# A change to a kernel

A Trainium2 kernel in Tile. Each change is traced through the code before it is run; then its result is given, and at the end why.

## The inputs

The reference program's inputs, by name, type and shape:

~~~text
x: float32 [8, 100, 512]
ctx_1024: float32 [8, 722, 512]
L0_attn_Wi: float32 [512, 512]
L0_attn_bi: float32 [512]
L0_attn_Wg: float32 [512, 512]
L0_attn_bg: float32 [512]
L0_attn_Wo: float32 [512, 512]
L0_attn_bo: float32 [512]
L0_xattn_gamma_media: float32 [512]
L0_xattn_beta_media: float32 [512]
L0_xattn_gamma_lat: float32 [512]
L0_xattn_beta_lat: float32 [512]
L0_xattn_Wq: float32 [512, 1024]
L0_xattn_bq: float32 [1024]
L0_xattn_Wkv: float32 [512, 2048]
L0_xattn_bkv: float32 [2048]
L0_xattn_Wo: float32 [1024, 512]
L0_xattn_bo: float32 [512]
L0_ffn_Wr: float32 [512, 8]
L0_ffn_br: float32 [8]
L0_ffn_W1: float32 [8, 512, 2048]
L0_ffn_W2: float32 [8, 2048, 512]
~~~

## The kernel

This version passes the check below.

~~~python
from contextlib import ExitStack
import concourse.bass as bass
import concourse.tile as tile
from concourse import mybir
from concourse.masks import make_identity
from concourse._compat import with_exitstack
F32 = mybir.dt.float32
FR = mybir.dt.float32r
F16 = mybir.dt.float16
I32 = mybir.dt.int32
U32 = mybir.dt.uint32
AF = mybir.ActivationFunctionType
ALU = mybir.AluOpType
AX = mybir.AxisListType
PSUM = bass.MemoryType.PSUM
DRAM = bass.MemoryType.DRAM
P = 128
B, TQ, D = 8, 100, 512
NT = B * TQ
KD = D // P
M = 722
S = M + TQ
NKT = 7
H, DH = 8, 128
INNER = H * DH
NE, FF = 8, 2048
EPS = 1e-5
SCALE = DH ** -0.5
ROWS = H * TQ
class Kern:
    def __init__(self, ctx, tc, io):
        self.tc, self.nc, self.io = tc, tc.nc, io
        nc = tc.nc
        self.const = ctx.enter_context(tc.tile_pool(name="const", bufs=1))
        self.dram = ctx.enter_context(tc.tile_pool(name="scratch", bufs=1, space=DRAM))
        self.ps = ctx.enter_context(tc.tile_pool(name="ps", bufs=2, space=PSUM))
        self.small = ctx.enter_context(tc.tile_pool(name="small", bufs=4))
        self.ident = self.const.tile([P, P], F32, name="ident")
        make_identity(nc, self.ident)
        self.nw = 0
        self.mhalf = self.const.tile([P, 8], F32, name="mhalf")
        nc.gpsimd.memset(self.mhalf, -0.5)
    def pools(self, st):
        return lambda n, bufs, side="left": st.enter_context(
            self.tc.tile_pool(name=n, bufs=bufs, side=side, reuse_waits="tile"))
    def big(self, name):
        return self.ps.tile([P, 2, 512], F32, tag="big", name=name)
    def acc(self, name):
        return self.ps.tile([P, 512], F32, tag="acc", name=name)
    def tr(self, name):
        return self.ps.tile([P, 4, P], F32, tag="tr", name=name)
    def split(self, hi, lo, src):
        self.nc.scalar.copy(hi, src)
        self.nc.vector.tensor_tensor(lo, src, hi.bitcast(F32), ALU.subtract)
    def mm3(self, out, pairs):
        n = len(pairs)
        for i, ((ah, al), (bh, bl)) in enumerate(pairs):
            self.nc.tensor.matmul(out, al, bh, start=(i == 0), stop=False)
            self.nc.tensor.matmul(out, ah, bl, start=False, stop=False)
            self.nc.tensor.matmul(out, ah, bh, start=False, stop=(i == n - 1))
    def rows_bcast(self, pool, src, n, parts, name):
        t = pool.tile([parts, n], F32, name=name)
        self.nc.scalar.dma_start(t, src.rearrange("(o n) -> o n", o=1).to_broadcast([parts, n]))
        return t
    def rstd(self, out, var, n, parts):
        self.nc.vector.tensor_scalar(out, var, EPS, None, ALU.add)
        self.nc.gpsimd.tensor_tensor(out, out, self.mhalf[:parts, :n], ALU.pow)
    def stats(self, mv, src, parts):
        st = self.small.tile([P, 6], F32, tag="st", name="st")
        self.nc.vector.bn_stats(st[:parts], src)
        self.nc.vector.bn_aggr(mv, st[:parts])
    def norm(self, out, src, parts, act=False):
        mv = self.small.tile([P, 2], F32, tag="mv", name="mv")[:parts]
        r = self.small.tile([P, 1], F32, tag="r", name="r")[:parts]
        self.stats(mv, src, parts)
        self.rstd(r, mv[:, 1:2], 1, parts)
        if act:
            self.nc.vector.scalar_tensor_tensor(mv[:, 0:1], mv[:, 0:1], -1.0, r, ALU.mult, ALU.mult)
            self.nc.scalar.activation(out, src, AF.Identity, bias=mv[:, 0:1], scale=r)
        else:
            self.nc.vector.tensor_scalar(out, src, mv[:, 0:1], r, ALU.subtract, ALU.mult)
    def norm_affine(self, out, src, g, b, parts):
        mv = self.small.tile([P, 2], F32, tag="mv", name="mv")[:parts]
        r = self.small.tile([P, 1], F32, tag="r", name="r")[:parts]
        self.stats(mv, src, parts)
        self.rstd(r, mv[:, 1:2], 1, parts)
        self.nc.vector.scalar_tensor_tensor(out, src, mv[:, 0:1], g, ALU.subtract, ALU.mult)
        self.nc.vector.scalar_tensor_tensor(out, out, r, b, ALU.mult, ALU.add)
    def transpose_split(self, hi, lo, src, parts, name):
        t = self.tr(name)
        for k in range(KD):
            self.nc.tensor.transpose(t[:, k, :parts], src[:, k * P:(k + 1) * P], self.ident[:parts, :parts])
        self.split(hi, lo, t[:, :, :parts])
    def weight(self, raws, splits, src, name):
        i = self.nw
        self.nw += 1
        raw = raws[i % len(raws)].tile([P, 4, 512], F32, tag="wraw", name=name + "_raw")
        self.nc.sync.dma_start(raw, src)
        sp = splits[i % len(splits)]
        hi = sp.tile([P, 4, 512], FR, tag="whi", name=name + "_hi")
        lo = sp.tile([P, 4, 512], FR, tag="wlo", name=name + "_lo")
        self.split(hi, lo, raw)
        return hi, lo
    def phase_ab(self):
        nc, tc, io = self.nc, self.tc, self.io
        self.x1d = self.dram.tile([B, TQ, D], F32, name="x1d")
        self.lnd = self.dram.tile([2, B, TQ, D], F32, name="lnd")
        self.lntd = self.dram.tile([2, B, P, KD, TQ], F32, name="lntd")
        self.qpd = [self.dram.tile([P, KD, 4, ROWS], F32, name=f"qpd{i}") for i in range(2)]
        with ExitStack() as st:
            pool = self.pools(st)
            wp, one, t2, a2 = pool("abw", 3), pool("ab1", 1), pool("abt", 3), pool("a2", 2, "right")
            ast = st.enter_context(ExitStack())
            wa = self.pools(ast)("wa", 1, "right")
            def col(src, n, name):
                t = one.tile([P, n], F32, name=name)
                nc.scalar.dma_start(t, src.rearrange("(t p) -> p t", p=P), allow_slow_non_contiguous=True)
                return t
            def piece(w, et, name):
                raw = wp.tile([P, KD, 256], F32, tag="wraw", name=name + "_raw")
                nc.sync.dma_start(raw, io[w][:, et * 256:(et + 1) * 256].rearrange("(k p) e -> p k e", p=P))
                t = [wa.tile([P, KD, 256], FR, name=f"{name}_{i}") for i in range(2)]
                nc.scalar.copy(t[0], raw)
                (nc.vector if et else nc.gpsimd).tensor_tensor(t[1], raw, t[0].bitcast(F32), ALU.subtract)
                return t
            def weight(src, name):
                hi = wp.tile([P, 4, 512], FR, tag="whi", name=name + "_hi")
                lo = wp.tile([P, 4, 512], FR, tag="wlo", name=name + "_lo")
                for i in range(2):
                    raw = wp.tile([P, 2, 512], F32, tag="wraw", name=f"{name}_raw{i}")
                    k = slice(2 * i, 2 * i + 2)
                    nc.sync.dma_start(raw, src[:, k, :])
                    self.split(hi[:, k, :], lo[:, k, :], raw)
                return hi, lo
            xnT = [one.tile([P, KD, NT], FR, tag=f"T{i}", name=f"xnT{i}") for i in range(2)]
            def load_x(p):
                x = a2.tile([TQ, 2, D], F32, tag="x", name=f"x{p}")
                nc.sync.dma_start(x, io["x"][2 * p:2 * p + 2].rearrange("b t d -> t b d"))
                return x
            def norm_x(p, x):
                for j in range(2):
                    b = 2 * p + j
                    xn = a2.tile([TQ, D], F32, tag="xn", name=f"xn{b}")
                    self.norm(xn, x[:, j, :], TQ, act=True)
                    c = slice(b * TQ, (b + 1) * TQ)
                    self.transpose_split(xnT[0][:, :, c], xnT[1][:, :, c], xn, TQ, f"xnp{b}")
            xs = [load_x(0), load_x(1)]
            bg, bi = col(io["bg"], 4, "bg"), col(io["bi"], 4, "bi")
            norm_x(0, xs[0])
            wg = [piece("WgT", 0, "wg0")]
            wi = [piece("WiT", 0, "wi0")]
            norm_x(1, xs[1])
            wg.append(piece("WgT", 1, "wg1"))
            wi.append(piece("WiT", 1, "wi1"))
            xs = [load_x(2), load_x(3)]
            bq = col(io["bq"], H, "bq")
            bo = self.rows_bcast(one, io["bo"], D, TQ, "bo")
            gl = self.rows_bcast(one, io["gl"], D, TQ, "gl")
            bl = self.rows_bcast(one, io["bl"], D, TQ, "bl")
            wo = weight(io["WoT"].rearrange("(k p) e -> p k e", p=P), "wo")
            hT = [[t2.tile([P, 2, NT], FR, tag=f"h{i}", name=f"hT{i}_{p}") for i in range(2)] for p in range(2)]
            def gates(hf, et):
                c = slice(hf * 400, hf * 400 + 400)
                e = slice(et % 2 * P, (et % 2 + 1) * P)
                pt = self.big(f"ug{hf}{et}")
                for i, w in ((1, wg[et // 2]), (0, wi[et // 2])):
                    self.mm3(pt[:, i, :400], [((w[0][:, k, e], w[1][:, k, e]), (xnT[0][:, k, c], xnT[1][:, k, c])) for k in range(KD)])
                g = a2.tile([P, 2, 400], F32, tag="g", name=f"g{hf}{et}")
                g, u = g[:, 0, :], g[:, 1, :]
                nc.scalar.activation(g, pt[:, 1, :400], AF.Sigmoid, bias=bg[:, et:et + 1])
                nc.vector.tensor_scalar(u, g, -1.0, 1.0, ALU.mult, ALU.add)
                nc.vector.scalar_tensor_tensor(u, pt[:, 0, :400], bi[:, et:et + 1], u, ALU.add, ALU.mult)
                nc.vector.memset(g.rearrange("p (b t) -> p b t", t=TQ)[:, :, 0:1], 0.0)
                h = a2.tile([P, 400], F32, tag="h", name=f"h{hf}{et}")
                nc.vector.tensor_tensor_scan(h, g, u, 0.0, ALU.mult, ALU.add)
                t = hT[et // 2]
                self.split(t[0][:, et % 2, c], t[1][:, et % 2, c], h)
            lnT = []
            def latents(b):
                if not lnT:
                    lnT.extend(one.tile([P, KD, NT], FR, tag=f"T{i}", name=f"lnT{i}") for i in range(2))
                c = slice(b * TQ, (b + 1) * TQ)
                x = a2.tile([TQ, D], F32, tag="xr", name=f"xr{b}")
                nc.sync.dma_start(x, io["x"][b])
                nc.gpsimd.tensor_tensor(x, x, bo, ALU.add)
                o = self.acc(f"o{b}")
                self.mm3(o[:TQ], [((hT[k // 2][0][:, k % 2, c], hT[k // 2][1][:, k % 2, c]), (wo[0][:, k, :], wo[1][:, k, :])) for k in range(KD)])
                nc.vector.tensor_tensor(x, x, o[:TQ], ALU.add)
                nc.sync.dma_start(self.x1d[b], x)
                y = a2.tile([TQ, D], F32, tag="y", name=f"lat{b}")
                self.norm(y, x, TQ, act=True)
                self.norm_affine(y, y, gl, bl, TQ)
                return y
            def latents2(b, y):
                c = slice(b * TQ, (b + 1) * TQ)
                self.transpose_split(lnT[0][:, :, c], lnT[1][:, :, c], y, TQ, f"lnp{b}")
                t0 = a2.tile([TQ, D], FR, tag="ln0", bufs=1, name=f"ln0_{b}")
                t1 = a2.tile([TQ, D], FR, tag="ln1", bufs=1, name=f"ln1_{b}")
                nc.scalar.copy(t0, y)
                nc.gpsimd.tensor_tensor(t1, y, t0.bitcast(F32), ALU.subtract)
                for i, t in ((0, t0), (1, t1)):
                    nc.sync.dma_start(self.lnd[i, b], t.bitcast(F32))
                    nc.sync.dma_start(self.lntd[i, b], lnT[i][:, :, c].bitcast(F32))
            wqk = {}
            qTs = {}
            def qk_weights(hh):
                cw = slice(hh * 512, hh * 512 + 512)
                wqk[hh] = (weight(io["Wq"][:, cw].rearrange("(k p) e -> p k e", p=P), f"wq{hh}"),
                           weight(io["WkT"][cw, :].rearrange("(h p) d -> p h d", p=P), f"wk{hh}"))
            def q_heads(hp, hf):
                if hf == 0:
                    qTs[hp] = [t2.tile([P, 2, NT], FR, tag=f"h{i}", name=f"qT{i}_{hp}") for i in range(2)]
                c = slice(hf * 400, hf * 400 + 400)
                w = wqk[hp // 2][0]
                pt = self.big(f"q{hp}_{hf}")
                for j in range(2):
                    e = slice((2 * hp + j) % 4 * P, ((2 * hp + j) % 4 + 1) * P)
                    self.mm3(pt[:, j, :400], [((w[0][:, k, e], w[1][:, k, e]), (lnT[0][:, k, c], lnT[1][:, k, c])) for k in range(KD)])
                for j in range(2):
                    h = 2 * hp + j
                    nc.scalar.activation(qTs[hp][0][:, j, c], pt[:, j, :400], AF.Identity, bias=bq[:, h:h + 1])
                    nc.vector.scalar_tensor_tensor(qTs[hp][1][:, j, c], pt[:, j, :400], bq[:, h:h + 1], qTs[hp][0][:, j, c].bitcast(F32), ALU.add, ALU.subtract)
            def q_keys(hp, hf):
                c = slice(hf * 400, hf * 400 + 400)
                w, q = wqk[hp // 2][1], qTs[hp]
                for dt in range(KD):
                    d = slice(dt * P, (dt + 1) * P)
                    pt = self.big(f"qp{hp}{dt}{hf}")
                    stg = sp.tile([P, 4, 2, TQ], F32, tag="s", name=f"stg{hp}{dt}{hf}")
                    for j in range(2):
                        h = (2 * hp + j) % 4
                        self.mm3(pt[:, j, :400], [((w[0][:, h, d], w[1][:, h, d]), (q[0][:, j, c], q[1][:, j, c]))])
                    for j in range(2):
                        eng = nc.scalar.copy if j else nc.vector.tensor_copy
                        eng(stg[:, :, j, :], pt[:, j, :400].rearrange("p (b q) -> p b q", q=TQ))
                    nc.sync.dma_start(self.qpd[hf][:, dt, :, hp * 200:(hp + 1) * 200], stg.rearrange("p b j q -> p b (j q)"))
            gates(0, 0)
            gates(0, 1)
            norm_x(2, xs[0])
            gates(0, 2)
            norm_x(3, xs[1])
            gates(0, 3)
            ys = {}
            for b in range(4):
                gates(1, b)
                if b > 1:
                    latents2(b - 2, ys[b - 2])
                ys[b] = latents(b)
            ast.close()
            sp = self.pools(ast)("stg", 5, "right")
            qk_weights(0)
            ys[4] = latents(4)
            latents2(2, ys[2])
            ys[5] = latents(5)
            latents2(3, ys[3])
            q_heads(0, 0)
            ys[6] = latents(6)
            latents2(4, ys[4])
            ys[7] = latents(7)
            q_heads(1, 0)
            latents2(5, ys[5])
            q_keys(0, 0)
            latents2(6, ys[6])
            q_keys(1, 0)
            latents2(7, ys[7])
            q_heads(0, 1)
            q_heads(1, 1)
            q_keys(0, 1)
            qk_weights(1)
            q_heads(2, 0)
            q_keys(1, 1)
            q_heads(2, 1)
            q_keys(2, 0)
            q_heads(3, 0)
            q_keys(2, 1)
            q_heads(3, 1)
            q_keys(3, 0)
            q_keys(3, 1)
    def phase_c(self):
        nc, tc, io = self.nc, self.tc, self.io
        self.otd = [self.dram.tile([P, KD, 4, ROWS], F32, name=f"otd{i}") for i in range(2)]
        with ExitStack() as st:
            pool = self.pools(st)
            rawp, xta, qp = pool("craw", 8, "right"), pool("cxta", 1, "right"), pool("cq", 3, "right")
            xtb, two, xnp, one = pool("cxtb", 1), pool("c2", 2), pool("cxn", 9), pool("c1", 1)
            self.init_slots(one)
            gm = self.rows_bcast(one, io["gm"], D, P, "gm")
            bm = self.rows_bcast(one, io["bm"], D, P, "bm")
            groups = [(0, (128, 128)), (256, (128, 128)), (512, (128, 128, 32))]
            raws, xts, xns = {}, {}, {}
            def load(b):
                xts[b] = [(xtb if b % 2 else xta).tile([P, KD, S], FR, tag=f"xt{i}", name=f"xt{i}_{b}") for i in range(2)]
                for i in range(2):
                    nc.sync.dma_start(xts[b][i][:, :, M:].bitcast(F32), self.lntd[i, b])
                for kt in range(6):
                    n = min(P, M - kt * P)
                    raws[b, kt] = rawp.tile([P, D], F32, tag="raw", name=f"raw{b}_{kt}")
                    nc.sync.dma_start(raws[b, kt][:n], io["ctx"][b, kt * P:kt * P + n, :])
            def prep(b, kt):
                n = min(P, M - kt * P)
                x = raws[b, kt][:n]
                self.norm_affine(x, x, gm[:n], bm[:n], n)
                c = slice(kt * P, kt * P + n)
                self.transpose_split(xts[b][0][:, :, c], xts[b][1][:, :, c], x, n, f"xp{b}_{kt}")
            def keys(b, kt):
                t = [xnp.tile([P, D], FR, tag=f"xn{i}", name=f"xn{i}_{b}_{kt}") for i in range(2)]
                xns[b, kt] = t
                if kt < 6:
                    n = min(P, M - kt * P)
                    self.split(t[0][:n], t[1][:n], raws.pop((b, kt))[:n])
                for i in range(2):
                    if kt == 5:
                        nc.sync.dma_start(t[i][M - 5 * P:].bitcast(F32), self.lnd[i, b, :6 * P - M])
                    if kt == 6:
                        nc.sync.dma_start(t[i][:S - 6 * P].bitcast(F32), self.lnd[i, b, 6 * P - M:])
            def queries(u):
                b, (r0, rows) = u // 3, groups[u % 3]
                n = sum(rows)
                raw = qp.tile([P, KD, 288], F32, tag="qraw", bufs=2, name=f"qraw{u}")
                nc.sync.dma_start(raw[:, :, :n], self.qpd[b // 4][:, :, b % 4, r0:r0 + n])
                t = [qp.tile([P, KD, 288], FR, tag=f"q{i}", name=f"q{i}_{u}") for i in range(2)]
                self.split(t[0][:, :, :n], t[1][:, :, :n], raw[:, :, :n])
                return t
            def scores(u, q):
                b, (r0, rows) = u // 3, groups[u % 3]
                xt = xts[b]
                at = [two.tile([P, NKT, 288], FR, tag=f"at{i}", name=f"at{i}_{u}") for i in range(2)]
                o = 0
                for j, n in enumerate(rows):
                    c = slice(o, o + n)
                    sp = self.big(f"s{u}_{j}")
                    for i, (k0, k1) in enumerate(((0, 512), (512, S))):
                        self.mm3(sp[:n, i, :k1 - k0], [((q[0][:, k, c], q[1][:, k, c]), (xt[0][:, k, k0:k1], xt[1][:, k, k0:k1])) for k in range(KD)])
                    sv = sp.rearrange("p a c -> p (a c)")[:n, :S]
                    mx = self.small.tile([P, 1], F32, tag="mx", name="mx")[:n]
                    sm = self.small.tile([P, 1], F32, tag="sm", name="sm")[:n]
                    nc.vector.tensor_reduce(mx, sv, AX.X, ALU.max)
                    nc.vector.tensor_scalar(mx, mx, -SCALE, None, ALU.mult)
                    a = two.tile([P, S], F32, tag="a", name=f"a{u}_{j}")
                    nc.scalar.activation(a[:n], sv, AF.Exp, bias=mx, scale=SCALE, accum_out=sm)
                    nc.vector.reciprocal(sm, sm)
                    nc.scalar.mul(a[:n], a[:n], sm)
                    for k0, k1 in ((0, 4), (4, 6), (6, 7)):
                        t = self.tr(f"at{u}_{j}_{k0}")
                        kp = min(P, S - k0 * P)
                        for k in range(k0, k1):
                            nc.tensor.transpose(t[:kp, k - k0, :n], a[:n, k * P:k * P + kp], self.ident[:n, :n])
                        self.split(at[0][:kp, k0:k1, c], at[1][:kp, k0:k1, c], t[:kp, :k1 - k0, :n])
                    o += n
                return at
            def values(u, at):
                b, (r0, rows) = u // 3, groups[u % 3]
                n = sum(rows)
                ot = two.tile([P, KD, 288], F32, tag="ot", name=f"ot{u}")
                for dt in range(KD):
                    d = slice(dt * P, (dt + 1) * P)
                    o = self.acc(f"o{u}_{dt}")
                    pairs = []
                    for kt in range(NKT):
                        kp = min(P, S - kt * P)
                        x = xns[b, kt]
                        pairs.append(((x[0][:kp, d], x[1][:kp, d]), (at[0][:kp, kt, :n], at[1][:kp, kt, :n])))
                    self.mm3(o[:, :n], pairs)
                    (nc.scalar.copy if dt % 2 else nc.vector.tensor_copy)(ot[:, dt, :n], o[:, :n])
                nc.sync.dma_start(self.otd[b // 4][:, :, b % 4, r0:r0 + n], ot[:, :, :n])
            load(0)
            for kt in range(6):
                prep(0, kt)
            q = queries(0)
            for kt in range(7):
                keys(0, kt)
            last = None
            for u in range(3 * B):
                b = u // 3
                at = scores(u, q)
                self.fill_slots(u)
                if u + 1 < 3 * B:
                    q = queries(u + 1)
                if u % 3 == 0 and b + 1 < B:
                    load(b + 1)
                if b + 1 < B:
                    prep(b + 1, u % 3 * 2)
                    prep(b + 1, u % 3 * 2 + 1)
                if last is not None:
                    values(*last)
                if u % 3 == 0 and b:
                    for kt in range(7):
                        keys(b, kt)
                last = (u, at)
            values(*last)
    def init_slots(self, one):
        nc = self.nc
        W, NO = D + 4, 6
        self.xsd = self.dram.tile([NE * P, W], F32, name="xsd")
        self.xod = self.dram.tile([NO * P, W], F32, name="xod")
        empty = one.tile([P, W], F32, name="empty")
        nc.gpsimd.memset(empty, 0.0)
        nc.gpsimd.memset(empty[:, D + 2:D + 3].bitcast(U32), 4 * NT)
        self.empty = empty
    def fill_slots(self, i):
        if i < NE:
            self.nc.sync.dma_start(self.xsd[i * P:(i + 1) * P, :], self.empty)
        elif i < NE + 6:
            self.nc.sync.dma_start(self.xod[(i - NE) * P:(i - NE + 1) * P, :], self.empty)
    def phase_de(self):
        nc, tc, io = self.nc, self.tc, self.io
        NO, W = 6, D + 4
        self.x2d = self.dram.tile([NT, D], F32, name="x2d")
        with ExitStack() as st:
            pool = self.pools(st)
            raws, splits = [], []
            for i in range(4):
                raws.append(pool(f"er{i}", 1))
                splits.append(pool(f"es{i}", 1))
            one = pool("e1", 1)
            self.nw = 0
            eo = one.tile([1, NO], I32, name="eo")
            nov = one.tile([1, 1], I32, name="nov")
            xs = one.tile([TQ, B, W], F32, name="xs")
            slot = one.tile([TQ, B], U32, name="slot")
            self.oslot = one.tile([TQ, B], U32, name="oslot")
            wp = (raws, splits)
            more = st.enter_context(ExitStack())
            self.dense(wp, xs, slot, eo, nov, more)
            self.experts(wp, xs, slot, eo, nov)
    def dense(self, wp, xs, slot, eo, nov, more):
        nc, tc, io = self.nc, self.tc, self.io
        W, NO = D + 4, 6
        with ExitStack() as st:
            pool = self.pools(st)
            op = self.pools(more)("dop", 2, "right")
            d1, two, small = pool("d1", 1), pool("d2", 2), self.small
            def loads(hf, hp):
                raw = op.tile([P, KD, 4, 200], F32, tag="oraw", name=f"oraw{hf}{hp}")
                nc.sync.dma_start(raw, self.otd[hf][:, :, :, hp * 200:(hp + 1) * 200])
                return raw
            def value_weight(i):
                return self.weight(*wp, io["Wv"][:, i * 512:(i + 1) * 512].rearrange("(k p) e -> p k e", p=P), f"wv{i}")
            def out_weight(i):
                return self.weight(*wp, io["Wox"][i * 512:(i + 1) * 512, :].rearrange("(h p) d -> p h d", p=P), f"wox{i}")
            raws = {(0, 0): loads(0, 0)}
            wv, wo = [value_weight(0)], []
            bv = d1.tile([P, H], F32, name="bv")
            nc.sync.dma_start(bv, io["bv"].rearrange("(t p) -> p t", p=P), allow_slow_non_contiguous=True)
            wr = d1.tile([P, KD, NE], F32, name="wr")
            nc.sync.dma_start(wr, io["Wr"].rearrange("(k p) e -> p k e", p=P), allow_slow_non_contiguous=True)
            box = self.rows_bcast(d1, io["box"], D, TQ, "box")
            br = self.rows_bcast(d1, io["br"], NE, TQ, "br")
            iot = d1.tile([TQ, NE], F32, name="iot")
            nc.gpsimd.iota(iot, [[1, NE]], base=0, channel_multiplier=0, allow_small_or_imprecise_dtypes=True)
            tok = d1.tile([TQ, B], U32, name="tok")
            nc.gpsimd.iota(tok, [[TQ, B]], base=0, channel_multiplier=1)
            for i in (1, 2):
                nc.gpsimd.tensor_copy(xs[:, :, D + i].bitcast(U32), tok)
            nc.gpsimd.memset(xs[:, :, D + 3], 0.0)
            tri = d1.tile([TQ, TQ], F16, name="tri")
            ones = d1.tile([TQ, TQ], F16, name="ones")
            nc.gpsimd.memset(ones, 1.0)
            nc.gpsimd.affine_select(tri, ones, [[1, TQ]], ALU.is_ge, 0.0, base=0, channel_multiplier=-1)
            oh = d1.tile([TQ, B, NE], F16, name="oh")
            cum = d1.tile([TQ, B + 1, NE], F16, name="cum")
            nc.vector.memset(cum[:, 0, :], 0.0)
            t8 = lambda n, dt=F32: d1.tile([TQ, 8], dt, name=n)
            eid, rank = t8("eid"), t8("rank")
            ovs = {}
            V = nc.vector
            def values(hf, h):
                hp, j = h // 2, h % 2
                if h == 0:
                    ovs[hf] = [two.tile([P, H, 400], FR, tag=f"ov{i}", bufs=1, name=f"ov{i}_{hf}") for i in range(2)]
                if j == 0:
                    n = 4 * hf + hp + 1
                    if n < 8:
                        raws[n // 4, n % 4] = loads(n // 4, n % 4)
                    if h == 2 and hf == 0:
                        wv.append(value_weight(1))
                    if h in (4, 6) and hf == 0:
                        wo.append(out_weight(h // 2 - 2))
                e = slice(h % 4 * P, (h % 4 + 1) * P)
                w, ov = wv[h // 4], ovs[hf]
                t = [op.tile([P, KD, 4, TQ], FR, tag=f"ot{i}", name=f"ots{i}_{hf}{h}") for i in range(2)]
                self.split(t[0], t[1], raws[hf, hp][:, :, :, j * TQ:(j + 1) * TQ])
                a = self.big(f"ov{hf}{h}")[:, 0, :400]
                f = [y.rearrange("p k b q -> p k (b q)") for y in t]
                self.mm3(a, [((w[0][:, k, e], w[1][:, k, e]), (f[0][:, k, :], f[1][:, k, :])) for k in range(KD)])
                nc.scalar.activation(ov[0][:, h, :], a, AF.Identity, bias=bv[:, h:h + 1])
                V.scalar_tensor_tensor(ov[1][:, h, :], a, bv[:, h:h + 1], ov[0][:, h, :].bitcast(F32), ALU.add, ALU.subtract)
            def project(b):
                ov = ovs[b // 4]
                c = slice(b % 4 * TQ, (b % 4 + 1) * TQ)
                x = two.tile([TQ, D], F32, tag="x1", bufs=3, name=f"x1_{b}")
                nc.sync.dma_start(x, self.x1d[b])
                nc.gpsimd.tensor_tensor(x, x, box, ALU.add)
                a = self.acc(f"ox{b}")
                self.mm3(a[:TQ], [((ov[0][:, h, c], ov[1][:, h, c]), (wo[h // 4][0][:, h % 4, :], wo[h // 4][1][:, h % 4, :])) for h in range(H)])
                V.tensor_tensor(x, x, a[:TQ], ALU.add)
                nc.sync.dma_start(self.x2d[b * TQ:(b + 1) * TQ, :], x)
                self.norm(xs[:, b, :D], x, TQ)
            def route(b):
                y = xs[:, b, :D]
                t = self.tr(f"xr{b}")
                for k in range(KD):
                    nc.tensor.transpose(t[:, k, :TQ], y[:, k * P:(k + 1) * P], self.ident[:TQ, :TQ])
                xT = two.tile([P, KD, TQ], F32, tag="xrT", name=f"xrT{b}")
                nc.scalar.copy(xT, t[:, :, :TQ])
                lg = self.tr(f"lg{b}")[:TQ, 0, :NE]
                for k in range(KD):
                    nc.tensor.matmul(lg, xT[:, k, :], wr[:, k, :], start=(k == 0), stop=(k == KD - 1))
                pr = small.tile([TQ, NE], F32, tag="pr", name="pr")
                V.tensor_tensor(pr, lg, br, ALU.add)
                nc.scalar.activation(pr, pr, AF.Sigmoid)
                m8 = small.tile([TQ, 8], F32, tag="m8", name="m8")
                i8 = small.tile([TQ, 8], U32, tag="i8", name="i8")
                V.max_with_indices(m8, i8, pr)
                V.tensor_copy(eid[:, b:b + 1], i8[:, 0:1])
                V.tensor_scalar(oh[:, b, :], iot, eid[:, b:b + 1], None, ALU.is_equal)
                V.tensor_tensor(cum[:, b + 1, :], cum[:, b, :], oh[:, b, :], ALU.add)
                nc.gpsimd.tensor_copy(xs[:, b, D:D + 1], m8[:, 0:1])
            def place(b):
                pk = self.tr(f"pk{b}")[:TQ, 0, :NE]
                nc.tensor.matmul(pk, tri, oh[:, b, :], start=True, stop=False)
                nc.tensor.matmul(pk, ones, cum[:, b, :], start=False, stop=True)
                junk = small.tile([TQ, NE], F32, tag="junk", name="junk")
                far = small.tile([TQ, 1], F32, tag="far", name="far")
                r = rank[:, b:b + 1]
                V.scalar_tensor_tensor(junk, pk, -1.0, oh[:, b, :], ALU.add, ALU.mult, accum_out=r)
                V.tensor_scalar(far, r, float(P), 65536.0, ALU.is_ge, ALU.mult)
                V.scalar_tensor_tensor(far, eid[:, b:b + 1], float(P), far, ALU.mult, ALU.add)
                V.tensor_tensor(slot[:, b:b + 1], far, r, ALU.add)
                nc.gpsimd.indirect_dma_start(
                    out=self.xsd[:, :], out_offset=bass.IndirectOffsetOnAxis(ap=slot[:, b:b + 1], axis=0),
                    in_=xs[:, b, :], in_offset=None, bounds_check=NE * P - 1, oob_is_err=False)
            for h in range(H):
                values(0, h)
            project(0)
            for b in range(1, 4):
                values(1, 2 * b - 2)
                values(1, 2 * b - 1)
                project(b)
                route(b - 1)
                place(b - 1)
            values(1, 6)
            values(1, 7)
            more.close()
            wp[0].extend(self.pools(more)(f"er{4 + i}", 1, "right") for i in range(6))
            self.nw = 4
            route(3)
            place(3)
            for b in range(4, B):
                project(b)
                if b > 4:
                    route(b - 1)
                    place(b - 1)
            route(B - 1)
            place(B - 1)
            tot = self.acc("total")[:TQ, :NE]
            nc.tensor.matmul(tot, ones, cum[:, B, :], start=True, stop=True)
            sel = d1.tile([TQ, B, NE], F32, name="sel")
            ri, k, nb, nbi, inc, base, bt, one8, far8 = t8("ri", I32), t8("kk"), t8("nb"), t8("nbi", I32), t8("inc"), t8("base"), t8("bt"), t8("one8"), t8("far8")
            V.memset(one8, 1.0)
            V.tensor_scalar(nbi, tot, float(P - 1), None, ALU.add)
            V.tensor_scalar(nbi, nbi, 7, None, ALU.logical_shift_right)
            V.tensor_copy(nb, nbi)
            V.tensor_scalar(nb, nb, -1.0, 0.0, ALU.add, ALU.max)
            V.tensor_tensor_scan(inc, one8, nb, 0.0, ALU.mult, ALU.add)
            c6 = d1.tile([1, NO, NE], F32, name="c6")
            nc.gpsimd.iota(c6, [[1, NO], [0, NE]], base=0, channel_multiplier=0, allow_small_or_imprecise_dtypes=True)
            V.tensor_tensor(c6, inc[0:1].rearrange("p (o e) -> p o e", o=1).to_broadcast([1, NO, NE]), c6, ALU.is_le)
            ef = d1.tile([1, NO], F32, name="ef")
            V.tensor_reduce(ef, c6, AX.X, ALU.add)
            V.tensor_scalar(eo, ef, float(NE - 1), None, ALU.min)
            V.tensor_copy(nov, inc[0:1, NE - 1:NE])
            V.tensor_tensor(base, inc, nb, ALU.subtract)
            V.tensor_copy(ri, rank)
            V.tensor_scalar(ri, ri, 7, None, ALU.logical_shift_right)
            V.tensor_copy(k, ri)
            V.tensor_tensor(sel, oh, base.rearrange("p (o e) -> p o e", o=1).to_broadcast([TQ, B, NE]), ALU.mult)
            V.tensor_reduce(bt, sel, AX.X, ALU.add)
            V.scalar_tensor_tensor(bt, bt, float(P), rank, ALU.mult, ALU.add)
            V.tensor_scalar(far8, k, 0.0, 65536.0, ALU.is_equal, ALU.mult)
            V.scalar_tensor_tensor(bt, bt, -float(P), far8, ALU.add, ALU.add)
            oslot = self.oslot
            V.tensor_copy(oslot, bt)
    def experts(self, wp, xs, slot, eo, nov):
        nc, tc, io = self.nc, self.tc, self.io
        W = D + 4
        with ExitStack() as st:
            pool = self.pools(st)
            two, three = pool("x2", 2), pool("x3", 3)
            loaded = {}
            def begin(i):
                x = two.tile([P, W], F32, tag="xb", name=f"xb{i}")
                src = self.xsd[i * P:(i + 1) * P, :] if i < NE else self.xod[(i - NE) * P:(i - NE + 1) * P, :]
                nc.sync.dma_start(x, src)
                ids = x.bitcast(U32)
                res = two.tile([P, D], F32, tag="res", name=f"res{i}")
                nc.gpsimd.indirect_dma_start(
                    out=res, out_offset=None, in_=self.x2d[:, :],
                    in_offset=bass.IndirectOffsetOnAxis(ap=ids[:, D + 1:D + 2], axis=0))
                xT = [two.tile([P, KD, P], FR, tag=f"bT{j}", name=f"bT{j}_{i}") for j in range(2)]
                self.transpose_split(xT[0], xT[1], x[:, :D], P, f"bx{i}")
                return x, ids, res, xT
            def block(i, e, st, nxt):
                x, ids, res, xT = st
                w1 = io["W1"][e] if isinstance(e, int) else io["W1"][bass.ds(e, 1)].rearrange("o d f -> (o d) f")
                w2 = io["W2"][e] if isinstance(e, int) else io["W2"][bass.ds(e, 1)].rearrange("o d f -> (o d) f")
                hT, hs, out = {}, {}, None
                def turn(c):
                    t = [two.tile([P, 4, P], FR, tag=f"hT{c}{j}", bufs=1, name=f"hT{j}_{i}_{c}") for j in range(2)]
                    self.transpose_split(t[0], t[1], hs[c], P, f"hx{i}_{c}")
                    hT[c] = t
                for c in range(4):
                    w = self.weight(*wp, w1[:, c * 512:(c + 1) * 512].rearrange("(k p) f -> p k f", p=P), f"w1_{i}_{c}")
                    if c % 2 == 0:
                        a2 = self.big(f"h{i}_{c}")
                    a = a2[:, c % 2, :]
                    self.mm3(a, [((xT[0][:, k, :], xT[1][:, k, :]), (w[0][:, k, :], w[1][:, k, :])) for k in range(KD)])
                    hs[c] = three.tile([P, 512], F32, tag="h", name=f"h{i}_{c}")
                    nc.scalar.activation(hs[c], a, AF.Gelu)
                    if c:
                        turn(c - 1)
                    if c == 2 and nxt is not None:
                        out = begin(nxt)
                y = self.acc(f"y{i}")
                for c in range(4):
                    w = self.weight(*wp, w2[c * 512:(c + 1) * 512, :].rearrange("(k p) d -> p k d", p=P), f"w2_{i}_{c}")
                    if c == 1:
                        turn(3)
                    for k in range(4):
                        ah, al, bh, bl = hT[c][0][:, k, :], hT[c][1][:, k, :], w[0][:, k, :], w[1][:, k, :]
                        nc.tensor.matmul(y, al, bh, start=(c == k == 0), stop=False)
                        nc.tensor.matmul(y, ah, bl, start=False, stop=False)
                        nc.tensor.matmul(y, ah, bh, start=False, stop=(c == k == 3))
                nc.vector.scalar_tensor_tensor(res, y, x[:, D:D + 1], res, ALU.mult, ALU.add)
                nc.gpsimd.indirect_dma_start(
                    out=io["out"][:, :], out_offset=bass.IndirectOffsetOnAxis(ap=ids[:, D + 2:D + 3], axis=0),
                    in_=res, in_offset=None, bounds_check=NT - 1, oob_is_err=False)
                return out
            sp = [mybir.EngineType.SP]
            expert = lambda j: nc.values_load(eo[0:1, j:j + 1], engines=sp, min_val=0, max_val=NE - 1)
            st = begin(0)
            for i in range(NE + 2):
                if i == 1:
                    for b in range(B):
                        nc.gpsimd.indirect_dma_start(
                            out=self.xod[:, :], out_offset=bass.IndirectOffsetOnAxis(ap=self.oslot[:, b:b + 1], axis=0),
                            in_=xs[:, b, :], in_offset=None, bounds_check=6 * P - 1, oob_is_err=False)
                st = block(i, i if i < NE else expert(i - NE), st, i + 1 if i < NE + 1 else None)
            more = nc.values_load(nov[0:1, 0:1], min_val=0, max_val=6)
            with tc.If(more > 2):
                for j in range(2, 6):
                    block(NE + j, expert(j), begin(NE + j), None)
@with_exitstack
def kernel_body(ctx: ExitStack, tc: tile.TileContext, io):
    k = Kern(ctx, tc, io)
    k.phase_ab()
    k.phase_c()
    k.phase_de()
    return k
def kernel(**inputs):
    import numpy as np
    import concourse.bacc as bacc
    from concourse.bass_utils import run_bass_kernel_spmd
    a = {k: np.asarray(v) for k, v in inputs.items()}
    wkv = a["L0_xattn_Wkv"]
    host = {
        "x": a["x"], "ctx": a["ctx_1024"],
        "WiT": a["L0_attn_Wi"].T, "bi": a["L0_attn_bi"],
        "WgT": a["L0_attn_Wg"].T, "bg": a["L0_attn_bg"],
        "WoT": a["L0_attn_Wo"].T, "bo": a["L0_attn_bo"],
        "gm": a["L0_xattn_gamma_media"], "bm": a["L0_xattn_beta_media"],
        "gl": a["L0_xattn_gamma_lat"], "bl": a["L0_xattn_beta_lat"],
        "Wq": a["L0_xattn_Wq"], "bq": a["L0_xattn_bq"],
        "WkT": wkv[:, :INNER].T, "Wv": wkv[:, INNER:], "bv": a["L0_xattn_bkv"][INNER:],
        "Wox": a["L0_xattn_Wo"], "box": a["L0_xattn_bo"],
        "Wr": a["L0_ffn_Wr"], "br": a["L0_ffn_br"],
        "W1": a["L0_ffn_W1"], "W2": a["L0_ffn_W2"],
    }
    nc = bacc.Bacc("TRN2", target_bir_lowering=False, num_devices=1)
    arrays, io = {}, {}
    for name, v in host.items():
        v = np.ascontiguousarray(v)
        arrays["in_" + name] = v
        io[name] = nc.dram_tensor("in_" + name, v.shape, mybir.dt.from_np(v.dtype), kind="ExternalInput").ap()
    io["out"] = nc.dram_tensor("out", (NT, D), F32, kind="ExternalOutput").ap()
    with tile.TileContext(nc) as tc:
        kernel_body(tc, io)
    r = run_bass_kernel_spmd(nc, [arrays], core_ids=[0])
    return r.results[0]["out"].reshape(B, TQ, D)
~~~

## The check

Each version is built for the chip and then run in the instruction-level simulator with its race detector on. The run must end, and the outputs must be finite and agree with the reference within bounds. A version can fail by a data race, a semaphore race, a deadlock, NaN or inf, wrong values, a read of memory that it has not written, or a refusal by the build. The simulator fills memory that was never written with NaN and refuses most reads of bytes that still belong to an earlier tile. Tile gives a tile its slot at its first write; tiles of one tag take their slots in the order in which the code first writes them, while other ready work may be reordered; a deadlock over slots is found when the kernel is built.

## Change 1, to the kernel above

~~~diff
--- before.py
+++ after.py
@@ -109,7 +109,7 @@
         self.qpd = [self.dram.tile([P, KD, 4, ROWS], F32, name=f"qpd{i}") for i in range(2)]
         with ExitStack() as st:
             pool = self.pools(st)
-            wp, one, t2, a2 = pool("abw", 3), pool("ab1", 1), pool("abt", 3), pool("a2", 2, "right")
+            one, t2, wp, a2 = pool("ab1", 1), pool("abt", 3), pool("abw", 3), pool("a2", 2, "right")
             ast = st.enter_context(ExitStack())
             wa = self.pools(ast)("wa", 1, "right")
             def col(src, n, name):
@@ -157,6 +157,8 @@
             bo = self.rows_bcast(one, io["bo"], D, TQ, "bo")
             gl = self.rows_bcast(one, io["gl"], D, TQ, "gl")
             bl = self.rows_bcast(one, io["bl"], D, TQ, "bl")
+            self.gm = self.rows_bcast(self.const, io["gm"], D, P, "gm")
+            self.bm = self.rows_bcast(self.const, io["bm"], D, P, "bm")
             wo = weight(io["WoT"].rearrange("(k p) e -> p k e", p=P), "wo")
             hT = [[t2.tile([P, 2, NT], FR, tag=f"h{i}", name=f"hT{i}_{p}") for i in range(2)] for p in range(2)]
             def gates(hf, et):
@@ -225,14 +227,18 @@
                 w, q = wqk[hp // 2][1], qTs[hp]
                 for dt in range(KD):
                     d = slice(dt * P, (dt + 1) * P)
-                    pt = self.big(f"qp{hp}{dt}{hf}")
+                    if dt % 2:
+                        pt = [self.acc(f"qp{hp}{dt}{hf}{j}") for j in range(2)]
+                    else:
+                        pt = self.big(f"qp{hp}{dt}{hf}")
+                        pt = [pt[:, j, :] for j in range(2)]
                     stg = sp.tile([P, 4, 2, TQ], F32, tag="s", name=f"stg{hp}{dt}{hf}")
                     for j in range(2):
                         h = (2 * hp + j) % 4
-                        self.mm3(pt[:, j, :400], [((w[0][:, h, d], w[1][:, h, d]), (q[0][:, j, c], q[1][:, j, c]))])
+                        self.mm3(pt[j][:, :400], [((w[0][:, h, d], w[1][:, h, d]), (q[0][:, j, c], q[1][:, j, c]))])
                     for j in range(2):
                         eng = nc.scalar.copy if j else nc.vector.tensor_copy
-                        eng(stg[:, :, j, :], pt[:, j, :400].rearrange("p (b q) -> p b q", q=TQ))
+                        eng(stg[:, :, j, :], pt[j][:, :400].rearrange("p (b q) -> p b q", q=TQ))
                     nc.sync.dma_start(self.qpd[hf][:, dt, :, hp * 200:(hp + 1) * 200], stg.rearrange("p b j q -> p b (j q)"))
             gates(0, 0)
             gates(0, 1)
@@ -281,11 +287,10 @@
         self.otd = [self.dram.tile([P, KD, 4, ROWS], F32, name=f"otd{i}") for i in range(2)]
         with ExitStack() as st:
             pool = self.pools(st)
-            rawp, xta, qp = pool("craw", 8, "right"), pool("cxta", 1, "right"), pool("cq", 3, "right")
-            xtb, two, xnp, one = pool("cxtb", 1), pool("c2", 2), pool("cxn", 9), pool("c1", 1)
+            rawp, xta, ap = pool("craw", 8, "right"), pool("cxta", 1, "right"), pool("ca", 2, "right")
+            xtb, qp, two, xnp, one = pool("cxtb", 1), pool("cq", 3), pool("c2", 2), pool("cxn", 9), pool("c1", 1)
             self.init_slots(one)
-            gm = self.rows_bcast(one, io["gm"], D, P, "gm")
-            bm = self.rows_bcast(one, io["bm"], D, P, "bm")
+            gm, bm = self.gm, self.bm
             groups = [(0, (128, 128)), (256, (128, 128)), (512, (128, 128, 32))]
             raws, xts, xns = {}, {}, {}
             def load(b):
@@ -336,7 +341,7 @@
                     sm = self.small.tile([P, 1], F32, tag="sm", name="sm")[:n]
                     nc.vector.tensor_reduce(mx, sv, AX.X, ALU.max)
                     nc.vector.tensor_scalar(mx, mx, -SCALE, None, ALU.mult)
-                    a = two.tile([P, S], F32, tag="a", name=f"a{u}_{j}")
+                    a = ap.tile([P, S], F32, tag="a", name=f"a{u}_{j}")
                     nc.scalar.activation(a[:n], sv, AF.Exp, bias=mx, scale=SCALE, accum_out=sm)
                     nc.vector.reciprocal(sm, sm)
                     nc.scalar.mul(a[:n], a[:n], sm)
@@ -410,7 +415,8 @@
             pool = self.pools(st)
             raws, splits = [], []
             for i in range(4):
-                raws.append(pool(f"er{i}", 1))
+                if i < 2:
+                    raws.append(pool(f"er{i}", 1))
                 splits.append(pool(f"es{i}", 1))
             one = pool("e1", 1)
             self.nw = 0
@@ -439,7 +445,7 @@
             def out_weight(i):
                 return self.weight(*wp, io["Wox"][i * 512:(i + 1) * 512, :].rearrange("(h p) d -> p h d", p=P), f"wox{i}")
             raws = {(0, 0): loads(0, 0)}
-            wv, wo = [value_weight(0)], []
+            wv, wo = [value_weight(0), value_weight(1)], []
             bv = d1.tile([P, H], F32, name="bv")
             nc.sync.dma_start(bv, io["bv"].rearrange("(t p) -> p t", p=P), allow_slow_non_contiguous=True)
             wr = d1.tile([P, KD, NE], F32, name="wr")
@@ -466,33 +472,30 @@
             V = nc.vector
             def values(hf, h):
                 hp, j = h // 2, h % 2
-                if h == 0:
-                    ovs[hf] = [two.tile([P, H, 400], FR, tag=f"ov{i}", bufs=1, name=f"ov{i}_{hf}") for i in range(2)]
                 if j == 0:
+                    ovs[hf, hp] = [two.tile([P, 2, 400], FR, tag=f"ov{i}", bufs=6, name=f"ov{i}_{hf}{hp}") for i in range(2)]
                     n = 4 * hf + hp + 1
                     if n < 8:
                         raws[n // 4, n % 4] = loads(n // 4, n % 4)
-                    if h == 2 and hf == 0:
-                        wv.append(value_weight(1))
                     if h in (4, 6) and hf == 0:
                         wo.append(out_weight(h // 2 - 2))
                 e = slice(h % 4 * P, (h % 4 + 1) * P)
-                w, ov = wv[h // 4], ovs[hf]
+                w, ov = wv[h // 4], ovs[hf, hp]
                 t = [op.tile([P, KD, 4, TQ], FR, tag=f"ot{i}", name=f"ots{i}_{hf}{h}") for i in range(2)]
                 self.split(t[0], t[1], raws[hf, hp][:, :, :, j * TQ:(j + 1) * TQ])
                 a = self.big(f"ov{hf}{h}")[:, 0, :400]
                 f = [y.rearrange("p k b q -> p k (b q)") for y in t]
                 self.mm3(a, [((w[0][:, k, e], w[1][:, k, e]), (f[0][:, k, :], f[1][:, k, :])) for k in range(KD)])
-                nc.scalar.activation(ov[0][:, h, :], a, AF.Identity, bias=bv[:, h:h + 1])
-                V.scalar_tensor_tensor(ov[1][:, h, :], a, bv[:, h:h + 1], ov[0][:, h, :].bitcast(F32), ALU.add, ALU.subtract)
+                nc.scalar.activation(ov[0][:, j, :], a, AF.Identity, bias=bv[:, h:h + 1])
+                V.scalar_tensor_tensor(ov[1][:, j, :], a, bv[:, h:h + 1], ov[0][:, j, :].bitcast(F32), ALU.add, ALU.subtract)
             def project(b):
-                ov = ovs[b // 4]
+                ov = [ovs[b // 4, i] for i in range(4)]
                 c = slice(b % 4 * TQ, (b % 4 + 1) * TQ)
-                x = two.tile([TQ, D], F32, tag="x1", bufs=3, name=f"x1_{b}")
+                x = two.tile([TQ, D], F32, tag="x1", name=f"x1_{b}")
                 nc.sync.dma_start(x, self.x1d[b])
                 nc.gpsimd.tensor_tensor(x, x, box, ALU.add)
-                a = self.acc(f"ox{b}")
-                self.mm3(a[:TQ], [((ov[0][:, h, c], ov[1][:, h, c]), (wo[h // 4][0][:, h % 4, :], wo[h // 4][1][:, h % 4, :])) for h in range(H)])
+                a = self.big(f"ox{b}")[:, 0, :]
+                self.mm3(a[:TQ], [((ov[h // 2][0][:, h % 2, c], ov[h // 2][1][:, h % 2, c]), (wo[h // 4][0][:, h % 4, :], wo[h // 4][1][:, h % 4, :])) for h in range(H)])
                 V.tensor_tensor(x, x, a[:TQ], ALU.add)
                 nc.sync.dma_start(self.x2d[b * TQ:(b + 1) * TQ, :], x)
                 self.norm(xs[:, b, :D], x, TQ)
@@ -503,7 +506,7 @@
                     nc.tensor.transpose(t[:, k, :TQ], y[:, k * P:(k + 1) * P], self.ident[:TQ, :TQ])
                 xT = two.tile([P, KD, TQ], F32, tag="xrT", name=f"xrT{b}")
                 nc.scalar.copy(xT, t[:, :, :TQ])
-                lg = self.tr(f"lg{b}")[:TQ, 0, :NE]
+                lg = self.acc(f"lg{b}")[:TQ, :NE]
                 for k in range(KD):
                     nc.tensor.matmul(lg, xT[:, k, :], wr[:, k, :], start=(k == 0), stop=(k == KD - 1))
                 pr = small.tile([TQ, NE], F32, tag="pr", name="pr")
@@ -517,7 +520,7 @@
                 V.tensor_tensor(cum[:, b + 1, :], cum[:, b, :], oh[:, b, :], ALU.add)
                 nc.gpsimd.tensor_copy(xs[:, b, D:D + 1], m8[:, 0:1])
             def place(b):
-                pk = self.tr(f"pk{b}")[:TQ, 0, :NE]
+                pk = self.acc(f"pk{b}")[:TQ, :NE]
                 nc.tensor.matmul(pk, tri, oh[:, b, :], start=True, stop=False)
                 nc.tensor.matmul(pk, ones, cum[:, b, :], start=False, stop=True)
                 junk = small.tile([TQ, NE], F32, tag="junk", name="junk")
@@ -532,25 +535,29 @@
                     in_=xs[:, b, :], in_offset=None, bounds_check=NE * P - 1, oob_is_err=False)
             for h in range(H):
                 values(0, h)
-            project(0)
-            for b in range(1, 4):
-                values(1, 2 * b - 2)
-                values(1, 2 * b - 1)
+            for b in range(4):
                 project(b)
-                route(b - 1)
-                place(b - 1)
-            values(1, 6)
-            values(1, 7)
+                values(1, b)
+                if b:
+                    route(b - 1)
+                if b > 1:
+                    place(b - 2)
+            for h in range(4, H):
+                values(1, h)
+                if h == 5:
+                    route(3)
+                if h % 2 == 0:
+                    place(h // 2)
             more.close()
-            wp[0].extend(self.pools(more)(f"er{4 + i}", 1, "right") for i in range(6))
+            wp[0].extend(self.pools(more)(f"er{2 + i}", 1, "right") for i in range(6))
             self.nw = 4
-            route(3)
-            place(3)
             for b in range(4, B):
                 project(b)
                 if b > 4:
                     route(b - 1)
-                    place(b - 1)
+                if b > 5:
+                    place(b - 2)
+            place(B - 2)
             route(B - 1)
             place(B - 1)
             tot = self.acc("total")[:TQ, :NE]
~~~

### Trace

**Step 1: the hunks in order.**
- Phase AB pools: `one, t2, wp, a2` are opened in a new order, so left-side addresses move.
- `self.gm`, `self.bm`: two [128, 512] F32 tiles in `self.const`, loaded on the scalar queue in phase AB.
- `q_keys`: for odd `dt` the two halves go to two `acc` tiles; for even `dt` they stay in one `big`.
- Phase C pools: `qp` moves left, `ca` (bufs 2, right) holds `a`, and `gm, bm` come from `self`.
- `scores`: `a` comes from `ap`.
- Phase DE: two left raw pools instead of four.
- `dense`: `value_weight(1)` is loaded at once; `ov` is cut into per-pair tiles [128, 2, 400], bufs 6; `x1` drops to 2; `project` uses `big`; `lg` and `pk` use `acc`.
- The driver loops over values, project, route and place are reordered; the right raw pools become er2..er7.

**Step 2: names and first writers.** Does phase C read `gm` before anything writes it? `rows_bcast` issues `dma_start(t, src...)` in phase AB, before `phase_c` is called, and returns `t`. `prep` reads `gm[:n], bm[:n]` with n at most 128 of 128 parts. The const pool outlives every phase and each name has its own tile. Tile supplies the DMA wait. `self.init_slots(one)` still has its `one`. The closure name `ap` collides with nothing read in `phase_c`.

**Step 3: `q_keys` PSUM.** Banks: `big` 2×2, `acc` 2×1, `tr` 2×1, total 8, unchanged. Trip dt=0: `pt` is a list of two [128, 512] slices in separate banks. Trip dt=1: `acc` tiles j=0 and j=1 take both slots. Could the pair starve? The first write of j=0 needs the previous `acc` user finished, and j=1 the one before that. For the first odd trip of `q_keys(0, 0)` those are `o7` and `o6`, freed by `tensor_tensor(x, x, o[:TQ], ALU.add)` in `latents`. At dt=3 the slots are freed by the vector and scalar copies at dt=1, which depend only on earlier matmuls and a `stg` slot. `stg` (5 slots) is freed by its DMA to `qpd`. No `acc` tile is requested between j=0 and j=1, so no circular wait forms. Each j writes [:, :400] and the copy reads [:, :400]: same bytes, FP32, one bank per matmul. `start=True` clears bits over the bank it writes, and each group has its own bank, in line with the PSUM page of the Trainium skill.

**Step 4: space in phase AB.** Per partition: abw 3×(4096+8192+8192)=61440; ab1 25600+6144+96=31840; abt 6×6400=38400; a2 8192+4096+6400+3200+4096+4096+4096=34176; wa 8×4096=32768. That is 198624. Const is 512+32+4096=4640, and small, ten tags of four 32-byte slots, 1280. The total is 204544 against about 212992 usable. It fits by some 8 KiB.

**Step 5: space in phase C.** Right: 16384+26304+2×3296=49280. Left: cxtb 26304, cq 9216+27648=36864, c2 32256+9216=41472, cxn 36864, c1 2080, together 143584. With 5920 the total is 198784. `a` keeps two slots as before.

**Step 6: space in phase DE.** Left base: raws 16384, splits 65536, e1 16640. The right `dop` is 2×(12800+6400+6400)=51200. d1 is about 3.9 KiB. d2: ov 12×3200=38400, x1 4096, xrT 3200, so 45696. The sum with 5920 is about 205250, more than 7 KiB below the limit. In `experts` the right side holds 6×8192=49152, x2 and x3 about 39 KiB, well below.

**Step 7: weights.** `self.nw = 0`; wv0 uses raws[0], splits[0]; wv1 raws[1], splits[1]; wox0 raws[0], splits[2]; wox1 raws[1], splits[3]. Does wox0 wait for something that needs wox0? It needs the split of wv0, which depends on its DMA alone. All four hi/lo pairs stay in separate pools. After `more.close()` `wp[0]` has 2+6=8 entries; `nw = 4` gives raws[4], splits[0]. That split slot waits for the last use of wv0, at `values(1, 3)`; splits[1] for `values(1, 7)`; splits[2] and [3] for `project(7)`. All are written before `experts`. Pool names er0, er1, er2..er7 are distinct.

**Step 8: `ov` slots.** `values(0, 0..7)` makes pairs (0,0)..(0,3): slots 0..3. The second loop:
- b=0: `project(0)` reads `ovs[0, 0..3]`; `values(1, 0)` makes (1,0), slot 4.
- b=1: `values(1, 1)` has j=1 and reuses (1,0).
- b=2: `values(1, 2)` makes (1,1), slot 5.
- b=3: `project(3)` is the last reader of half 0; `values(1, 3)` fills (1,1).

Then h=4 makes (1,2), which needs slot 0, freed by `project(3)` already written; h=6 makes (1,3). Would five slots' worth of demand ever precede `project(3)`? Only two new pairs do, and six slots exist. `project(4)` reads (1,0)..(1,3), all filled. The index `ov[h // 2][0][:, h % 2, c]` matches the write at `[:, j, :]` with hp=h//2, and c stays within 400.

**Step 9: raw loads.** At `values(0, 6)` n=4 loads (1,0), before `values(1, 0)`; at `values(1, 2)` n=6 loads (1,2). n=8 is skipped at h=6. `oraw` with 2 slots: the load for n is written before the read of n−1, and the slot it takes belonged to n−2, whose reads are written earlier. `wo.append` runs at h=4 and 6 of half 0, before `project(0)`.

**Step 10: route and place order.** Loop one: b=1 route(0); b=2 route(1), place(0); b=3 route(2), place(1). Then h=4 place(2); h=5 route(3); h=6 place(3). Tail: b=5 route(4); b=6 route(5), place(4); b=7 route(6), place(5); then place(6), route(7), place(7). Each runs once. Does place(b) see what it needs? It reads `oh[:, b, :]`, `eid[:, b:b + 1]` and `cum[:, b, :]`; route(b) writes the first two and route(b−1) the third. route(3) at h=5 follows `project(3)`, which writes `xs[:, 3, :D]`. The count reaches `cum[:, 8, :]` after route(7), ahead of `total`.

**Step 11: PSUM in dense.** `project` takes `big[:, 0, :]`, [:100] by 512 FP32, one bank; the `big` tile of the following `values` is a separate pair of banks. `lg` and `pk` are [100, 8] at the start of an `acc` bank, each started with start=True and read by Vector with a single PSUM input. Each is released before any later `acc` needs it. `x1` with two slots is freed by its x2d store and the norm; neither waits on a later `x1`.

**Step 12: weighing.** No added operand breaks an engine rule, no read precedes its writer, every slot wait traced above points backward, and the space totals fit. The riskiest new access is pair (1,2) overwriting the slot of (0,0); the line `project(b)` in `for b in range(4)`, ahead of `for h in range(4, H)`, closes it. The remaining doubt is how the builder accounts for space and for pool regions reused between phases. The forecast is that the version passes.

Verdict before the run: it passes the check (chance of passing: 90 in 100).

### Result

The version passed the check.

## Why change 1 passed

A near version deadlocked:

~~~text
DeadlockException: Deadlock detected!
Tile ov0_1_8313 (needed by I-8334, InstActivation from kernel.py::489) is waiting for a slot of tag 'ov0' of pool 'd2' (bufs=1); all of that tag's slots are held by ov0_0_8101.
Tile ox1_8358 (needed by I-8359, InstMatmult from kernel.py::58) is waiting for a slot of tag 'big' of pool 'ps' (bufs=2); all of that tag's slots are held by ov10_8321, ov11_8340.
Tile ots0_14_8543 (needed by I-8545, InstTensorCopy from kernel.py::53) is waiting for a slot of tag 'ot0' of pool 'dop' (bufs=2); all of that tag's slots are held by ots0_12_8430, ots0_13_8449.
[cut]
~~~

From that version to this one (the hunks that bear on the fault; one other is left out):

~~~diff
--- before.py
+++ after.py
@@ -472,7 +473,6 @@
             def values(hf, h):
                 hp, j = h // 2, h % 2
-                if h == 0:
-                    ovs[hf] = [two.tile([P, H, 400], FR, tag=f"ov{i}", bufs=1, name=f"ov{i}_{hf}") for i in range(2)]
                 if j == 0:
+                    ovs[hf, hp] = [two.tile([P, 2, 400], FR, tag=f"ov{i}", bufs=6, name=f"ov{i}_{hf}{hp}") for i in range(2)]
                     n = 4 * hf + hp + 1
                     if n < 8:
@@ -481,5 +481,5 @@
                         wo.append(out_weight(h // 2 - 2))
                 e = slice(h % 4 * P, (h % 4 + 1) * P)
-                w, ov = wv[h // 4], ovs[hf]
+                w, ov = wv[h // 4], ovs[hf, hp]
                 t = [op.tile([P, KD, 4, TQ], FR, tag=f"ot{i}", name=f"ots{i}_{hf}{h}") for i in range(2)]
                 self.split(t[0], t[1], raws[hf, hp][:, :, :, j * TQ:(j + 1) * TQ])
@@ -487,14 +487,14 @@
                 f = [y.rearrange("p k b q -> p k (b q)") for y in t]
                 self.mm3(a, [((w[0][:, k, e], w[1][:, k, e]), (f[0][:, k, :], f[1][:, k, :])) for k in range(KD)])
-                nc.scalar.activation(ov[0][:, h, :], a, AF.Identity, bias=bv[:, h:h + 1])
-                V.scalar_tensor_tensor(ov[1][:, h, :], a, bv[:, h:h + 1], ov[0][:, h, :].bitcast(F32), ALU.add, ALU.subtract)
+                nc.scalar.activation(ov[0][:, j, :], a, AF.Identity, bias=bv[:, h:h + 1])
+                V.scalar_tensor_tensor(ov[1][:, j, :], a, bv[:, h:h + 1], ov[0][:, j, :].bitcast(F32), ALU.add, ALU.subtract)
             def project(b):
-                ov = ovs[b // 4]
+                ov = [ovs[b // 4, i] for i in range(4)]
                 c = slice(b % 4 * TQ, (b % 4 + 1) * TQ)
-                x = two.tile([TQ, D], F32, tag="x1", bufs=3, name=f"x1_{b}")
+                x = two.tile([TQ, D], F32, tag="x1", name=f"x1_{b}")
                 nc.sync.dma_start(x, self.x1d[b])
                 nc.gpsimd.tensor_tensor(x, x, box, ALU.add)
                 a = self.big(f"ox{b}")[:, 0, :]
-                self.mm3(a[:TQ], [((ov[0][:, h, c], ov[1][:, h, c]), (wo[h // 4][0][:, h % 4, :], wo[h // 4][1][:, h % 4, :])) for h in range(H)])
+                self.mm3(a[:TQ], [((ov[h // 2][0][:, h % 2, c], ov[h // 2][1][:, h % 2, c]), (wo[h // 4][0][:, h % 4, :], wo[h // 4][1][:, h % 4, :])) for h in range(H)])
                 V.tensor_tensor(x, x, a[:TQ], ALU.add)
                 nc.sync.dma_start(self.x2d[b * TQ:(b + 1) * TQ, :], x)
@@ -536,23 +536,27 @@
             for h in range(H):
                 values(0, h)
-            project(0)
-            for b in range(1, 4):
-                values(1, 2 * b - 2)
-                values(1, 2 * b - 1)
+            for b in range(4):
                 project(b)
-                route(b - 1)
-                place(b - 1)
-            values(1, 6)
-            values(1, 7)
+                values(1, b)
+                if b:
+                    route(b - 1)
+                if b > 1:
+                    place(b - 2)
+            for h in range(4, H):
+                values(1, h)
+                if h == 5:
+                    route(3)
+                if h % 2 == 0:
+                    place(h // 2)
             more.close()
-            wp[0].extend(self.pools(more)(f"er{4 + i}", 1, "right") for i in range(6))
+            wp[0].extend(self.pools(more)(f"er{2 + i}", 1, "right") for i in range(6))
             self.nw = 4
-            route(3)
-            place(3)
             for b in range(4, B):
                 project(b)
                 if b > 4:
                     route(b - 1)
-                    place(b - 1)
+                if b > 5:
+                    place(b - 2)
+            place(B - 2)
             route(B - 1)
             place(B - 1)
~~~

In the printed code, the easiest place to break is the handover of `ov` slots between the two halves while `project` and `values` share the PSUM tag `big`.

The near version had one `ov0` slot holding a whole half. Its driver wrote `values(1, 0)` and `values(1, 1)` before `project(1)`. The message gives the cycle:
- `ov0_1` waits for `ov0_0`, which `project(1)` to `project(3)` still read.
- `ox1` waits for `big`, held by `ov10` and `ov11`.
- Those are emptied only by the `nc.scalar.activation(ov[0]...` and Vector lines that write the waiting `ov` tiles.

The earlier passing kernel had the same single slot and the same order. There `a = self.acc(f"ox{b}")` let the remaining projections run on another tag.

This version keeps `big`, but `bufs=6` gives pairs (1,0) and (1,1) free slots beside the four pairs of half 0. `for b in range(4)` writes `project(3)` before `for h in range(4, H)` asks for pair (1,2). So no `big` tile of `values` waits for a later projection. Whether the slots or the order alone would do was not run.

The rule comes from the message and the tag order that the check states: a slot wait must not depend on work that needs a later tile of a tag the waiter already fills.

On a chip. No chip run of this version is shown, and a pass in the simulator leaves that open.

The trace in hindsight. The forecast was right. Step 8 decided it, with six pair slots and `project(3)` ahead of pair (1,2).

Step 3 is false in "The first write of j=0 needs the previous `acc` user finished, and j=1 the one before that": with two slots taken in turn, j=0 follows `o6`, the one before last, and j=1 follows `o7`, the last.

Step 6 is false in "about 3.9 KiB": the d1 tiles come to 3872 bytes, 3.8 KiB. Its "about 39 KiB" is 38976 bytes, 38.1 KiB. The total stands.

Step 11 treated `big` only as separate banks and left the shared tag untested. The pass settles the doubt on space and on reuse between phases.

To carry over. When an accumulator moves to a PSUM tag that another stage also uses, follow what frees that stage's tiles: if their evacuation writes an SBUF slot that the moved work must first release, check slot count and code order together.
